# A change to a kernel

A Trainium2 kernel in raw Bass. Each change is traced through the code before it is run; then its result is given, and at the end why.

## The reference

~~~python
import numpy as np
import jax
import jax.numpy as jnp
def _softmax(x, axis=-1):
    return jax.nn.softmax(x, axis=axis)
def _gelu(x):
    return jax.nn.gelu(x, approximate=True)
def _silu(x):
    return jax.nn.silu(x)
def _sigmoid(x):
    return jax.nn.sigmoid(x)
def _layernorm(x, axis=-1, eps=1e-05):
    m = jnp.mean(x, axis=axis, keepdims=True)
    v = jnp.var(x, axis=axis, keepdims=True)
    return (x - m) / jnp.sqrt(v + eps)
def _scatter_add(tgt, idx, src, axis=0):
    return tgt.at[idx].add(src)
def _segment_sum(src, seg, n):
    return jax.ops.segment_sum(src, seg, n)
kernel_name = 'mk_adj_preln_d2_adj_r2_ae166f'
def setup_inputs(seed: int=0):
    np.random.seed(seed)
    _w = jnp.asarray
    def _rec_inputs():
        import jax
        import jax.numpy as jnp
        _gk = jax.random.key(seed)
        x = -0.0002928 + 1 * jax.random.normal(jax.random.fold_in(_gk, 1), (1354, 512), jnp.float32)
        _a = jax.random.bernoulli(jax.random.fold_in(_gk, 2), 0.0118168, (1354, 1354))
        _a = jnp.logical_or(_a, jnp.eye(1354, dtype=bool))
        _af = _a.astype(jnp.float32)
        _af = _af * jax.random.uniform(jax.random.fold_in(_gk, 3), (1354, 1354), jnp.float32, 0.05, 1)
        adj = _af
        return (x, adj)
    x, adj = _rec_inputs()
    def _L0_gnn_setup():
        import jax, jax.numpy as jnp
        import numpy as np
        D_IN, D_ATTN, STEPS = (512, 64, 2)
        P_TOP, TAU, LN_EPS = (0.9, 1.0, 1e-05)
        N = 2048
        def _xavier(key, shape):
            fan_in, fan_out = (shape[0], shape[1])
            lim = jnp.sqrt(6.0 / (fan_in + fan_out))
            return jax.random.uniform(key, shape, jnp.float32, -lim, lim)
        def _adj_from_feats(Xa, W1, W2, W3):
            Q = Xa @ W1
            K = Xa @ W3
            logits = Q @ W2 @ K.T / TAU
            n = logits.shape[1]
            order = jnp.argsort(-logits, axis=1)
            vals = jnp.take_along_axis(logits, order, axis=1)
            probs = jax.nn.softmax(vals, axis=1)
            csum = jnp.cumsum(probs, axis=1)
            k_i = jnp.sum(csum < P_TOP, axis=1) + 1
            keep = jnp.arange(n)[None, :] < k_i[:, None]
            masked_sorted = jnp.where(keep, vals, -jnp.inf)
            rows = jnp.arange(n)[:, None]
            masked = jnp.full_like(logits, -jnp.inf).at[rows, order].set(masked_sorted)
            return jax.nn.softmax(masked, axis=1)
        key = jax.random.key(seed)
        ks = jax.random.split(key, 12)
        X = jax.random.normal(ks[0], (N, D_IN), jnp.float32)
        S = jax.random.uniform(ks[1], (N, N), jnp.float32)
        W1 = _xavier(ks[2], (D_IN, D_ATTN))
        W3 = _xavier(ks[3], (D_IN, D_ATTN))
        W2 = _xavier(ks[4], (D_ATTN, D_ATTN))
        U1_0 = _xavier(ks[5], (D_IN, D_IN))
        U1_1 = _xavier(ks[6], (D_IN, D_IN))
        U2_0 = _xavier(ks[7], (D_IN, D_IN))
        U2_1 = _xavier(ks[8], (D_IN, D_IN))
        gamma = jnp.ones((D_IN,), jnp.float32)
        beta = jnp.zeros((D_IN,), jnp.float32)
        return {'X': X, 'S': S, 'W1': W1, 'W2': W2, 'W3': W3, 'U1_0': U1_0, 'U1_1': U1_1, 'U2_0': U2_0, 'U2_1': U2_1, 'gamma': gamma, 'beta': beta}
    _L0_gnn_all = _L0_gnn_setup()
    _L0_gnn_in = {k: v for k, v in _L0_gnn_all.items() if k in ('W1', 'W2', 'W3', 'U1_0', 'U1_1', 'U2_0', 'U2_1', 'gamma', 'beta')}
    del _L0_gnn_all
    def _L1_gnn_setup():
        import jax, jax.numpy as jnp
        import numpy as np
        N = 4096
        D = 512
        def adjacent_mat(adj):
            adj = adj + jnp.eye(adj.shape[0], dtype=adj.dtype)
            deg = jnp.sum(adj, axis=1)
            dinv = jnp.where(deg > 0, deg ** (-0.5), 0.0).astype(adj.dtype)
            return dinv[:, None] * adj * dinv[None, :]
        key = jax.random.key(seed)
        k1, k2 = jax.random.split(key)
        x = jax.random.normal(k1, (N, D), dtype=jnp.float32)
        Coefficient2 = 1e-08 * jnp.ones((N, N), dtype=jnp.float32)
        A = jax.random.uniform(k2, (N, N), dtype=jnp.float32)
        return {'x': x, 'Coefficient2': Coefficient2, 'A': A}
    _L1_gnn_all = _L1_gnn_setup()
    _L1_gnn_in = {k: v for k, v in _L1_gnn_all.items() if k in ()}
    del _L1_gnn_all
    return {'x': x, 'adj': adj, 'L0_gnn_W1': _L0_gnn_in['W1'], 'L0_gnn_W2': _L0_gnn_in['W2'], 'L0_gnn_W3': _L0_gnn_in['W3'], 'L0_gnn_U1_0': _L0_gnn_in['U1_0'], 'L0_gnn_U1_1': _L0_gnn_in['U1_1'], 'L0_gnn_U2_0': _L0_gnn_in['U2_0'], 'L0_gnn_U2_1': _L0_gnn_in['U2_1'], 'L0_gnn_gamma': _L0_gnn_in['gamma'], 'L0_gnn_beta': _L0_gnn_in['beta']}
def reference(x, adj, L0_gnn_W1, L0_gnn_W2, L0_gnn_W3, L0_gnn_U1_0, L0_gnn_U1_1, L0_gnn_U2_0, L0_gnn_U2_1, L0_gnn_gamma, L0_gnn_beta):
    import jax
    import jax.numpy as jnp
    def _L0_gnn_ref(X, S, W1, W2, W3, U1_0, U1_1, U2_0, U2_1, gamma, beta):
        import jax, jax.numpy as jnp
        import numpy as np
        D_IN, D_ATTN, STEPS = (512, 64, 2)
        P_TOP, TAU, LN_EPS = (0.9, 1.0, 1e-05)
        N = 2048
        def _xavier(key, shape):
            fan_in, fan_out = (shape[0], shape[1])
            lim = jnp.sqrt(6.0 / (fan_in + fan_out))
            return jax.random.uniform(key, shape, jnp.float32, -lim, lim)
        def _adj_from_feats(Xa, W1, W2, W3):
            Q = Xa @ W1
            K = Xa @ W3
            logits = Q @ W2 @ K.T / TAU
            n = logits.shape[1]
            order = jnp.argsort(-logits, axis=1)
            vals = jnp.take_along_axis(logits, order, axis=1)
            probs = jax.nn.softmax(vals, axis=1)
            csum = jnp.cumsum(probs, axis=1)
            k_i = jnp.sum(csum < P_TOP, axis=1) + 1
            keep = jnp.arange(n)[None, :] < k_i[:, None]
            masked_sorted = jnp.where(keep, vals, -jnp.inf)
            rows = jnp.arange(n)[:, None]
            masked = jnp.full_like(logits, -jnp.inf).at[rows, order].set(masked_sorted)
            return jax.nn.softmax(masked, axis=1)
        n = X.shape[0]
        S = S + jnp.eye(n, dtype=X.dtype)
        R = S / jnp.clip(S.sum(axis=1, keepdims=True), 1e-12)
        Z = jnp.zeros_like(X)
        Xf, Xa = (X, X)
        U1s, U2s = ((U1_0, U1_1), (U2_0, U2_1))
        for s in range(STEPS):
            A = _adj_from_feats(Xa, W1, W2, W3)
            Xf = R @ Xf
            Xa = A @ Xa
            Z = Z + (Xf @ U1s[s] + Xa @ U2s[s])
        Y = X + Z
        mu = Y.mean(axis=-1, keepdims=True)
        var = Y.var(axis=-1, keepdims=True)
        return (Y - mu) * jax.lax.rsqrt(var + LN_EPS) * gamma + beta
    def _L1_gnn_ref(x, Coefficient2, A):
        import jax, jax.numpy as jnp
        import numpy as np
        N = 4096
        D = 512
        def adjacent_mat(adj):
            adj = adj + jnp.eye(adj.shape[0], dtype=adj.dtype)
            deg = jnp.sum(adj, axis=1)
            dinv = jnp.where(deg > 0, deg ** (-0.5), 0.0).astype(adj.dtype)
            return dinv[:, None] * adj * dinv[None, :]
        A_c = jax.lax.stop_gradient(A)
        adj = adjacent_mat((A_c + A_c.T) * 0.5)
        y = Coefficient2 @ adj
        y = y @ x
        return y
    h = jnp.maximum(_layernorm(x, axis=-1), 0.0)
    x = x + _L0_gnn_ref(h, adj, L0_gnn_W1, L0_gnn_W2, L0_gnn_W3, L0_gnn_U1_0, L0_gnn_U1_1, L0_gnn_U2_0, L0_gnn_U2_1, L0_gnn_gamma, L0_gnn_beta)
    h = jnp.maximum(_layernorm(x, axis=-1), 0.0)
    x = x + _L1_gnn_ref(h, adj, adj)
    return x
_drawn_inputs = setup_inputs
def setup_inputs(seed=0):
    import zlib
    import numpy as np
    out = dict(_drawn_inputs(seed))
    spreads = {'L0_gnn_gamma': (1.0, 0.2), 'L0_gnn_beta': (0.0, 0.1)}
    factors = {}
    for name, (base, spread) in spreads.items():
        noise = np.random.default_rng([zlib.crc32(name.encode()), seed]).standard_normal(out[name].shape)
        drawn = base * np.exp(spread * noise) if base else spread * noise
        out[name] = jnp.asarray(drawn.astype(out[name].dtype))
    for name, factor in factors.items():
        out[name] = (out[name] * factor).astype(out[name].dtype)
    return out
~~~

## The kernel

This version passes the check below. Parts that the changes do not touch are left out, as marked.

~~~python
from contextlib import ExitStack
import concourse.bass as bass
from concourse import mybir
F32 = mybir.dt.float32
F32R = mybir.dt.float32r
BF16 = mybir.dt.bfloat16
I32 = mybir.dt.int32
U32 = mybir.dt.uint32
ALU = mybir.AluOpType
ACT = mybir.ActivationFunctionType
AX = mybir.AxisListType
RMAX = bass.bass_isa.ReduceOp.max
P = 128
TOP_P = 0.9
LN_EPS = 1e-5
LAYER_EPS = 1e-5
# ... lines 17 to 21 left out
def gnn_kernel(nc, x, adj, w1, w2, w3, u1_0, u1_1, u2_0, u2_1, gamma, beta, out):
    N, D = x.shape
    NT = -(-N // P)
    KB = D // P
    DA = w2.shape[0]
# ... lines 27 to 29 left out
    HALF = KB * D
# ... lines 31 to 37 left out
    def rows(i):
        return P if i < NT - 1 else LAST
# ... lines 40 to 43 left out
    with ctx:
        def sb(name, shape, dt=F32):
            return ctx.enter_context(nc.sbuf_tensor(name, shape, dt))
        def sem(name):
            return ctx.enter_context(nc.semaphore(name))
# ... lines 49 to 58 left out
        E = sb("E", [P, NT * N])
        XA = sb("XA", [P, 2 * NT * D], F32R)
        XB = sb("XB", [P, 2 * NT * D], F32R)
        PAN = sb("PAN", [P, 4 * HALF], F32R)
        AR = sb("AR", [P, 2 * N])
        X = sb("X", [P, 2 * (N + 8)])
        Q = sb("Q", [P, N], F32R)
        TR = sb("TR", [P, 2 * 2 * D], F32R)
        STG = sb("STG", [P, 4 * D])
        ident_r = sb("ident_r", [P, P], F32R)
        ident2_r = sb("ident2_r", [P, P], F32R)
        ident = ident_r[:, :].bitcast(F32)
        state = sb("state", [P, 13 * NT])
        mask = sb("mask", [P, 2 * NT], U32)
        cand = sb("cand", [P, 8])
        take = sb("take", [P, 8])
# ... lines 75 to 81 stand in the diff
            state[:, k * NT:(k + 1) * NT] for k in range(13))
        lo_var, ln_rstd, ln_shift, up_f = nmax, m_hi, t_try, rD
        mean_var = state[:, 2 * NT:4 * NT]
        half_dinv = t_try
        dinv = S
        up, down = mask[:, 0:NT], mask[:, NT:2 * NT]
        def Et(i):
            return E[0:rows(i), i * N:(i + 1) * N]
        def xh(i):
            return E[0:rows(i), i * D:(i + 1) * D]
        def u1_raw(j):
            o = NT * D + j * HALF
            return E[:, o:o + HALF]
# ... lines 95 to 97 left out
        def u1(j, half, k):
            o = (2 * j + half) * HALF + k * D
            return XB[:, o:o + D]
        def ht(i, half):
            o = (i // BT % 2) * 2 * BT * D + half * BT * D
            return XB[:, o:o + BT * D].rearrange("p (k t c) -> p t k c", k=KB, t=BT)[:, i % BT]
        def ht_batch(b, half, k, c):
            o = (b % 2) * 2 * BT * D + half * BT * D + k * BT * P
            return XB[:, o:o + c]
        KO = 4 * HALF
        def keys(half, a, b):
            o = KO + half * N
            return XB[:, o + a:o + b]
        def htl(slot):
            o = KO + slot * 2 * D
            return XB[:, o:o + 2 * D]
        def gst(half, i):
            o = KO + 4 * D + half * D
            return XB[0:rows(i), o:o + D]
# ... lines 117 to 134 left out
        def stg(slot, i=0):
            return STG[0:rows(i), slot * D:(slot + 1) * D]
# ... lines 137 to 143 left out
        BIG = [ctx.enter_context(nc.psum_tensor(f"BIG{k}", [P, 3 * 512], F32)) for k in range(2)]
        ACC = [ctx.enter_context(nc.psum_tensor(f"ACC{k}", [P, 512], F32)) for k in range(2)]
# ... lines 146 to 155 left out
        part_loaded = [sem(f"part_loaded{k}") for k in range(2)]
# ... lines 157 to 185 left out
        u1_high = sem("u1_high")
        u1_low = sem("u1_low")
# ... lines 188 to 203 left out
        product_made = sem("product_made")
        product_read = sem("product_read")
# ... lines 206 to 212 left out
        v_high = sem("v_high")
        v_low = sem("v_low")
        part_made = sem("part_made")
        rg_made = sem("rg_made")
# ... lines 217 to 230 stand in the diff
        both_summed = sem("both_summed")
        y1_made = sem("y1_made")
        y1_high = sem("y1_high")
        y1_low = sem("y1_low")
# ... lines 235 to 239 left out
        taken = sem("taken")
        def uses(i):
            return i // 2 + 1
        def total(slot):
            return (NT - slot + 1) // 2
# ... lines 245 to 258 left out
        def _(sp):
            for i in range(NT):
                sp.dma_start(xh(i), x[span(i), :]).then_inc(x_loaded[i], 16)
                if i == 1:
# ... lines 263 to 266 left out
                    sp.dma_start(stg(2)[0:DA, 0:DA], w2).then_inc(w_loaded, 16)
# ... lines 268 to 435 left out
        def _(pool):
# ... lines 437 to 445 left out
            def link(ins):
                own[0] += 1
                ins.then_inc(pool_own, 1)
                pool.wait_ge(pool_own, own[0])
# ... lines 450 to 465 left out
            def w_low_part(i):
                o = (2 + i % 2) * D
                pool.wait_ge(w_high, i + 1)
                nc.gpsimd.tensor_tensor(nat(XA, 1, i), AR[0:rows(i), o:o + D], nat(XA, 0, i).bitcast(F32),
                                        ALU.subtract).then_inc(w_low, 1)
# ... lines 471 to 484 left out
        def _(act):
            own = [0]
            def link(ins):
                own[0] += 1
                ins.then_inc(act_own, 1)
                act.wait_ge(act_own, own[0])
            act.wait_ge(w1t_turned, 1)
            nc.scalar.copy(STG[0:DA, 3 * D:4 * D], ACC[0][0:DA, :]).then_inc(w1t_copied, 1)
            act.wait_ge(w12_made, 1)
            for which, src in ((0, ACC[1][:, 0:KB * DA]), (1, stg(1)[:, 0:KB * DA])):
                for twin in range(2):
                    last = nc.scalar.copy(
                        wqk(which, 0).rearrange("p (k a) -> p k a", k=KB)[:, :, twin * DA:(twin + 1) * DA],
                        src.rearrange("p (k a) -> p k a", k=KB))
            last.then_inc(wqk_high, 1)
            def ln_roots(b):
                act.wait_ge(ln_var, b + 1)
                g = slice(b * BT, min((b + 1) * BT, NT))
                nc.scalar.activation(m_lo[:, g], lo_var[:, g], ACT.Sqrt).then_inc(ln_root, 1)
            def ht_high_part(i):
# ... lines 505 to 508 left out
                nc.scalar.copy(ht(i, 0), ACC[i % 2][:, :].rearrange("p (k c) -> p k c", k=KB)).then_inc(t_high, 1)
            def batch_high_part(b):
# ... lines 511 to 513 left out
                nc.scalar.copy(Q[:, o:o + c], BIG[b % 2][:, 0:c])
                nc.scalar.copy(keys(0, o, o + c), BIG[b % 2][:, 512:512 + c]).then_inc(qk_high, 1)
            def t_high_part(n):
# ... lines 517 to 521 left out
                nc.scalar.copy(tr(n % 2, 0), ACC[bank(n)][:, :]).then_inc(t_high, 1)
            def qk_high_part(i):
# ... lines 524 to 526 left out
                a = ACC[1]
                nc.scalar.copy(Q[:, o:o + c], a[:, 0:c])
                nc.scalar.copy(keys(0, o, o + c), a[:, P:P + c]).then_inc(qk_high, 1)
            for i in range(NT + 1):
                if i in (0, 3, 7):
                    ln_roots((i + 1) // BT)
                if i < NT:
                    act.wait_ge(ln_scale, i // BT + 1)
                    nc.scalar.activation(xh(i), xh(i), ACT.Relu, bias=ln_shift[0:rows(i), i:i + 1],
                                         scale=ln_rstd[0:rows(i), i:i + 1]).then_inc(h_made, 1)
                    act.wait_ge(h_made, i + 1)
                    nc.scalar.copy(nat(XA, 0, i), xh(i)).then_inc(h_high, 1)
                if i >= 1:
# ... lines 540 to 545 stand in the diff
                act.wait_ge(max_made, NT * s + i + 1)
                R = rows(i)
                nc.scalar.activation(Et(i), BIG[i % 2][0:R, 0:N], ACT.Exp, bias=nmax[0:R, i:i + 1],
                                     accum_out=S[0:R, i:i + 1]).then_inc(exp_made, 1)
            for i in range(NT):
                if i == 0:
                    act.wait_ge(h_stored, 16 * NT)
                    act.wait_ge(h_low, NT)
                    act.wait_ge(turned, NT)
# ... lines 555 to 566 stand in the diff
                if i:
                    act.wait_ge(row_summed, i)
                nc.scalar.activation(X[0:R, N + 8:2 * N + 8], ar(i), ACT.Copy,
                                     accum_out=rowsum[0:R, i:i + 1]).then_inc(row_summed, 1)
            def panel_high_part(p):
                act.wait_ge(panel_turned, p + 1)
                if p >= 2:
                    act.wait_ge(product_made, p - 1)
                if 2 <= p < NT + 2:
                    act.wait_ge(panel_stored[p % 2], 16 * uses(p - 2))
                if p == 2 * NT:
                    act.wait_ge(rg_made, NT)
                nc.scalar.copy(pan(p % 2, 0), BIG[p % 2][:, 0:NW]).then_inc(panel_high, 1)
            def g_high_part(i):
# ... lines 581 to 583 left out
                nc.scalar.copy(gst(0, i), ACC[1][0:rows(i), :]).then_inc(g_high, 1)
            def product_out(p, scale):
                i = p % NT
                act.wait_ge(product_made, p + 1)
                if p >= 2:
                    act.wait_ge(turned, NT + p - 1)
                nc.scalar.activation(stg(2 + p % 2, i), ACC[0][0:rows(i), :], ACT.Copy,
                                     scale=scale[0:rows(i), i:i + 1]).then_inc(product_read, 1)
# ... lines 592 to 606 left out
            for i in range(NT):
# ... lines 608 to 612 left out
                product_out(NT + i, rD)
# ... lines 614 to 617 left out
            def u2_high_part(j):
                act.wait_ge(u2_loaded, 16 * (j + 1))
                if j == 0:
                    act.wait_ge(product_made, 2 * NT)
                    act.wait_ge(qk_made, qk_count(NT - 1))
                nc.scalar.copy(u2(j, 0), AR[:, 0:HALF]).then_inc(u2_high, 1)
            u2_high_part(0)
            for i in range(NT):
                exps(1, i)
                if i == 6:
                    u2_high_part(1)
            for i in range(NT):
                act.wait_ge(v_made, i + 1)
# ... lines 631 to 659 stand in the diff
            panel_high_part(2 * NT)
            for i in range(NT + 4):
                if 0 <= i - 2 < NT:
                    y_norm(i - 2)
                if 0 <= i - 3 < NT:
# ... lines 665 to 674 stand in the diff
                act.wait_ge(product_made, p - 1)
                nc.scalar.copy(pan(p % 2, 0), col2(i)).then_inc(panel_high, 1)
            def y1_part(i):
                act.wait_ge(product_made, 3 * NT + i + 1)
                if i >= 2:
                    act.wait_ge(y1_low, i - 1)
                else:
                    act.wait_ge(x1_stored[i % 2], 16 * total(i % 2))
                    act.wait_ge(x1_stored[1 - i % 2], 16 * total(1 - i % 2))
                R = rows(i)
                nc.scalar.activation(stg(2 + i % 2, i), ACC[(3 * NT + i) % 2][0:R, :], ACT.Copy,
                                     scale=half_dinv[0:R, i:i + 1]).then_inc(product_read, 1)
                act.wait_ge(product_read, 3 * NT + i + 1)
                nc.scalar.copy(nat(XB, 0, i), stg(2 + i % 2, i)).then_inc(y1_high, 1)
# ... lines 689 to 694 left out
        def _(dve):
            own = [0]
            def link(ins):
                own[0] += 1
                ins.then_inc(dve_own, 1)
                dve.wait_ge(dve_own, own[0])
# ... lines 701 to 706 stand in the diff
                nc.vector.memset(X[:, k * (N + 8) + N:(k + 1) * (N + 8)], 0.0)
            nc.vector.memset(ACC[0][:, :], 0.0)
            nc.vector.memset(ACC[1][:, :], 0.0).then_inc(zeroed, 1)
            dve.wait_ge(zeroed, 1)
            dve.wait_ge(ident_made, 1)
            nc.vector.tensor_copy(ident_r[:], draft_ident)
            nc.vector.tensor_scalar(ident2_r[:], draft_ident, 2.0, None, ALU.mult).then_inc(idents_r_made, 1)
            dve.wait_ge(wqk_high, 1)
            for which, src in ((0, ACC[1][:, 0:KB * DA]), (1, stg(1)[:, 0:KB * DA])):
                for twin in range(2):
                    def part(half):
                        return wqk(which, half).rearrange("p (k a) -> p k a", k=KB)[:, :, twin * DA:(twin + 1) * DA]
                    last = nc.vector.tensor_tensor(part(1), src.rearrange("p (k a) -> p k a", k=KB),
                                                   part(0).bitcast(F32), ALU.subtract)
            last.then_inc(wqk_low, 1)
            def inverse_root(out_, a, root, t):
                link(nc.vector.reciprocal(out_, root))
                link(nc.vector.tensor_tensor(t, out_, out_, ALU.mult))
                link(nc.vector.tensor_tensor(t, t, a, ALU.mult))
                link(nc.vector.tensor_scalar(t, t, -0.5, 1.5, ALU.mult, ALU.add))
                link(nc.vector.tensor_tensor(out_, out_, t, ALU.mult))
            def ln_stats(b):
                for i in batch(b):
                    R = rows(i)
                    dve.wait_ge(x_loaded[i], 16)
                    link(nc.vector.bn_stats(small[0:R, 0:6], xh(i)))
                    link(nc.vector.bn_aggr(mean_var[0:R, 2 * i:2 * i + 2], small[0:R, 0:6]))
# ... lines 734 to 736 left out
                nc.vector.tensor_scalar(lo_var[:, g], mv[:, 1, g], LAYER_EPS, None, ALU.add).then_inc(ln_var, 1)
# ... lines 738 to 740 left out
                nc.vector.scalar_tensor_tensor(out=ln_shift[:, g], in0=ln_shift[:, g], scalar=-1.0,
                                               in1=ln_rstd[:, g], op0=ALU.mult, op1=ALU.mult).then_inc(ln_scale, 1)
            def ht_low_part(i):
                dve.wait_ge(t_high, i + 1)
                nc.vector.tensor_tensor(ht(i, 1), ACC[i % 2][:, :].rearrange("p (k c) -> p k c", k=KB),
                                        ht(i, 0).bitcast(F32), ALU.subtract).then_inc(t_low, 1)
            def batch_low_part(b):
# ... lines 748 to 750 left out
                nc.vector.tensor_tensor(Q[DA:P, o:o + c], BIG[b % 2][DA:P, 0:c], Q[DA:P, o:o + c].bitcast(F32),
                                        ALU.subtract)
                nc.vector.tensor_tensor(keys(1, o, o + c), BIG[b % 2][:, 512:512 + c],
                                        keys(0, o, o + c).bitcast(F32), ALU.subtract).then_inc(qk_low, 1)
# ... lines 755 to 766 left out
            def t_low_part(n):
                dve.wait_ge(t_high, n + 1)
                nc.vector.tensor_tensor(tr(n % 2, 1), ACC[bank(n)][:, :], tr(n % 2, 0).bitcast(F32),
                                        ALU.subtract).then_inc(t_low, 1)
            def qk_low_part(i):
                dve.wait_ge(qk_high, qk_count(i))
                o, c = i * P, rows(i)
                a = ACC[1]
                nc.vector.tensor_tensor(Q[DA:P, o:o + c], a[DA:P, 0:c], Q[DA:P, o:o + c].bitcast(F32), ALU.subtract)
                nc.vector.tensor_tensor(keys(1, o, o + c), a[:, P:P + c], keys(0, o, o + c).bitcast(F32),
                                        ALU.subtract).then_inc(qk_low, 1)
            def row_max(s, i):
                dve.wait_ge(logits_made, NT * s + i + 1)
                R = rows(i)
                nc.vector.tensor_reduce(nmax[0:R, i:i + 1], BIG[i % 2][0:R, 0:N], AX.X, ALU.max,
# ... lines 782 to 794 stand in the diff
                                        ALU.subtract).then_inc(panel_low, 1)
            def column_sum(i):
                dve.wait_ge(panel_high, i + 1)
                c = BIG[i % 2][:, 0:NW].rearrange("p (k c) -> p k c", c=P)[:, :, 0:rows(i)]
                if i == 0:
                    link(nc.vector.tensor_reduce(colsum, c, AX.X, ALU.add))
                else:
                    link(nc.vector.tensor_reduce(up_f, c, AX.X, ALU.add))
                    link(nc.vector.tensor_tensor(colsum, colsum, up_f, ALU.add))
            def row_scale(i):
                dve.wait_ge(row_summed, i + 1)
                R = rows(i)
                link(nc.vector.tensor_scalar(rR[0:R, i:i + 1], rowsum[0:R, i:i + 1], 1.0, 1e-12, ALU.add, ALU.max))
                nc.vector.reciprocal(rR[0:R, i:i + 1], rR[0:R, i:i + 1]).then_inc(rR_made, 1)
            def g_low_part(i):
                dve.wait_ge(g_high, i + 1)
                nc.vector.tensor_tensor(gst(1, i), ACC[1][0:rows(i), :], gst(0, i).bitcast(F32),
                                        ALU.subtract).then_inc(g_low, 1)
# ... lines 813 to 821 left out
            def u2_low_part(j):
                dve.wait_ge(u2_high, j + 1)
                nc.vector.tensor_tensor(u2(j, 1), AR[:, 0:HALF], u2(j, 0).bitcast(F32),
                                        ALU.subtract).then_inc(u2_low, 1)
            def v_step(i):
                dve.wait_ge(v_made, i + 1)
                dve.wait_ge(h_loaded[i % 2], 16 * uses(i))
                R = rows(i)
                nc.vector.tensor_tensor(stg(i % 2, i), BIG[i % 2][0:R, 0:D], stg(i % 2, i),
                                        ALU.add).then_inc(part_made, 1)
                dve.wait_ge(v_high, i + 1)
                nc.vector.tensor_tensor(nat(XB, 1, i), BIG[i % 2][0:R, D:2 * D], nat(XB, 0, i).bitcast(F32),
                                        ALU.subtract).then_inc(v_low, 1)
            def rg2_step(i):
                dve.wait_ge(rg_made, i + 1)
                dve.wait_ge(part_loaded[i % 2], 16 * uses(i))
                R = rows(i)
                nc.vector.scalar_tensor_tensor(out=stg(i % 2, i), in0=ACC[i % 2][0:R, :], scalar=rR[0:R, i:i + 1],
                                               in1=stg(i % 2, i), op0=ALU.mult, op1=ALU.add).then_inc(part2_made, 1)
# ... lines 841 to 904 left out
            def choose(s, i):
                R = rows(i)
                p = NT * (1 + s) + i
                if i >= 2 or s:
                    dve.wait_ge(panel_turned, p - 1)
                if i == 1 and s == 0:
                    dve.wait_ge(row_summed, NT)
                nc.vector.tensor_copy(cum[0:R, 0:1], m_hi[0:R, i:i + 1])
                nc.vector.tensor_copy(rD[0:R, i:i + 1], m_hi[0:R, i:i + 1])
                if i == NT - 1:
                    nc.vector.memset(flag[:, 0:1], 0.0)
                link(nc.vector.scalar_tensor_tensor(out=xs(i), in0=Et(i), scalar=hi[0:R, i:i + 1], in1=Et(i),
                                                    op0=ALU.is_le, op1=ALU.mult))
                for _ in range(ROUNDS[s]):
                    round_of_eight(i, link)
                nc.vector.tensor_tensor(flag[0:R, 0:1], cum[0:R, 0:1], T[0:R, i:i + 1],
                                        ALU.is_lt).then_inc(flags_made, 1)
            def drained(ins):
                dve.drain()
            def weigh(s, i):
                R = rows(i)
                dve.wait_ge(flags_joined, NT * s + i + 1)
                short = dve.value_load(flag[0:1, 1:2].bitcast(I32), min_val=0, max_val=2 ** 30)
                with dve.If(short > 0):
                    with dve.Fori(0, MORE_ROUNDS):
                        round_of_eight(i, drained)
                    nc.vector.memset(turn[:, :], 0.0)
                    dve.drain()
                    nc.vector.tensor_tensor(turn[0:R, 0:1], cum[0:R, 0:1], T[0:R, i:i + 1], ALU.is_lt)
                    dve.drain()
                    nc.vector.transpose(turned_flags[:, :], turn[:, :])
                    dve.drain()
                    nc.vector.tensor_reduce(small[:, 1:2], turned_flags[:, :], AX.X, ALU.max)
                    dve.drain()
                    counts = [dve.value_load(small[q:q + 1, 1:2].bitcast(I32), min_val=0, max_val=2 ** 30)
                              for q in range(0, P, 32)]
                    for q in range(4):
                        with dve.If(counts[q] > 0):
                            with dve.Fori(0, ALL_ROUNDS):
                                round_of_eight(i, drained)
                            dve.drain()
                        dve.drain()
                if s == 0:
                    link(nc.vector.reciprocal(rD[0:R, i:i + 1], rD[0:R, i:i + 1]))
                    nc.vector.tensor_tensor(xs(i), Et(i), xs(i), ALU.subtract).then_inc(weights_made, 1)
                else:
                    nc.vector.reciprocal(rD[0:R, i:i + 1], rD[0:R, i:i + 1]).then_inc(taken, 1)
# ... lines 952 to 959 left out
            choose(0, 0)
            rg1_step(NT)
            weigh(0, 0)
            choose(0, 1)
            panel_low_part(NT)
            rg1_step(NT + 1)
            link(nc.vector.tensor_tensor(rowsum, colsum, rowsum, ALU.add))
            link(nc.vector.tensor_scalar(rowsum, rowsum, 0.5, 1.0, ALU.mult, ALU.add))
            for i in range(NT):
                if i + 1 < NT:
                    weigh(0, i + 1)
                if i >= 2:
                    qk_low_part(i - 2)
                if i + 2 < NT:
                    choose(0, i + 2)
# ... lines 975 to 980 left out
            qk_low_part(NT - 1)
            for i in range(NT):
                row_max(1, i)
                if i in (1, 7):
# ... lines 985 to 1000 stand in the diff
            dve.wait_ge(dinv_root, 1)
# ... lines 1002 to 1060 stand in the diff
                dve.wait_ge(row2_loaded[i % 2], 48 * uses(i))
                c = col2(i).rearrange("p (k c) -> p k c", c=P)
                b = BIG[p % 2][:, 0:NW].rearrange("p (k c) -> p k c", c=P)
                R = rows(i)
                nc.vector.tensor_tensor(c[:, 0:NT - 1, 0:R], b[:, 0:NT - 1, 0:R], c[:, 0:NT - 1, 0:R], ALU.add)
                nc.vector.tensor_tensor(c[0:LAST, NT - 1, 0:R], b[0:LAST, NT - 1, 0:R], c[0:LAST, NT - 1, 0:R],
                                        ALU.add).then_inc(both_summed, 1)
                dve.wait_ge(panel_high, p + 1)
                nc.vector.tensor_tensor(pan(p % 2, 1), col2(i), pan(p % 2, 0).bitcast(F32),
                                        ALU.subtract).then_inc(panel_low, 1)
            def y1_low_part(i):
                dve.wait_ge(y1_high, i + 1)
                nc.vector.tensor_tensor(nat(XB, 1, i), stg(2 + i % 2, i), nat(XB, 0, i).bitcast(F32),
                                        ALU.subtract).then_inc(y1_low, 1)
# ... lines 1075 to 1079 left out
            for i in range(NT):
                dve.wait_ge(last_made, i + 1)
                dve.wait_ge(x1_loaded[i % 2], 16 * uses(i))
                nc.vector.tensor_tensor(stg(i % 2, i), ACC[i % 2][0:rows(i), :], stg(i % 2, i),
                                        ALU.add).then_inc(out_made, 1)
        @block.tensor
        def _(pe):
# ... lines 1087 to 1090 left out
            for k in range(KB):
                last = nc.tensor.transpose(ACC[0][0:DA, k * P:(k + 1) * P], stg(0)[:, k * DA:(k + 1) * DA], ident)
            last.then_inc(w1t_turned, 1)
            pe.wait_ge(w1t_copied, 1)
            for k in range(KB):
                last = nc.tensor.matmul(ACC[1][:, k * DA:(k + 1) * DA], STG[0:DA, 3 * D + k * P:3 * D + (k + 1) * P],
                                        stg(2)[0:DA, 0:DA], start=True, stop=True)
            last.then_inc(w12_made, 1)
            pe.wait_ge(wqk_low, 1)
            def turn_tile(n, src, i):
                R = rows(i)
                for k in range(KB):
                    last = nc.tensor.transpose(ACC[bank(n)][:, k * P:k * P + R], src[:, k * P:(k + 1) * P],
                                               ident[0:R, 0:R])
                last.then_inc(turned, 1)
            def project(i, n):
# ... lines 1107 to 1109 left out
                for which in range(2):
                    m = 0
                    for wh, th in PASSES:
                        for k in range(KB):
                            last = nc.tensor.matmul(ACC[1][:, which * P:which * P + c], wqk(which, wh, k),
# ... lines 1115 to 1117 left out
                last.then_inc(qk_made, 1)
            def project_batch(b):
# ... lines 1120 to 1123 left out
                for which in range(2):
                    m = 0
                    for wh, th in PASSES:
                        for k in range(KB):
                            last = nc.tensor.matmul(BIG[b % 2][:, which * 512:which * 512 + c], wqk(which, wh, k),
# ... lines 1129 to 1140 left out
            def logits(s, i):
# ... lines 1142 to 1147 left out
                for a, b in chunks:
                    for half in range(2):
                        last = nc.tensor.matmul(BIG[i % 2][0:R, a:b], Q[:, i * P:i * P + R], keys(half, a, b),
# ... lines 1151 to 1154 left out
            def turn_panel(p, src):
                R = rows(p % NT)
                for k in range(NT):
                    c = rows(k)
                    last = nc.tensor.transpose(BIG[p % 2][0:c, k * P:k * P + R], src[:, k * P:k * P + c],
                                               ident[0:R, 0:R])
                last.then_inc(panel_turned, 1)
            def graph_product(i, slot, rhs, acc, also=None, ready=None):
# ... lines 1163 to 1169 left out
                for k in range(NT):
# ... lines 1171 to 1173 left out
                    for ph, rh in PASSES:
                        last = nc.tensor.matmul(acc[0:R, :], pan(slot, ph)[0:c, k * P:k * P + R], nat(rhs, rh, k),
# ... lines 1176 to 1178 left out
            def g_tile(i):
# ... lines 1180 to 1182 left out
                pe.wait_ge(ht_loaded[i % 2], 16 * uses(i))
                R = rows(i)
                m = 0
                for j in range(2):
                    for th, uh in PASSES:
                        for k in range(KB):
                            o = th * D + k * P
                            lhs = htl(i % 2)[:, o:o + P] if j == 0 else tr(n % 2, th, k)
                            last = nc.tensor.matmul(ACC[1][0:R, :], lhs[:, 0:R], u1(j, uh, k), start=(m == 0),
                                                    stop=(m == 6 * KB - 1))
                            m += 1
                last.then_inc(g_made, 1)
            def panel_of_adj(i):
                pe.wait_ge(adj_loaded[i % 2], 16 * uses(i))
# ... lines 1197 to 1202 left out
            def turn_product(n, i):
                pe.wait_ge(product_read, n - NT + 1)
                turn_tile(n, stg(2 + (n - NT) % 2, i), i)
# ... lines 1206 to 1216 left out
            for i in range(NT):
# ... lines 1218 to 1221 left out
                        pe.wait_ge(g_low, i - 1)
                    turn_product(NT + i - 1, i - 1)
                pe.wait_ge(panel_high, i + 1)
                pe.wait_ge(panel_low, i + 1)
# ... lines 1226 to 1232 stand in the diff
            turn_product(2 * NT - 1, NT - 1)
            panel_of_weights(NT)
            g_tile(NT - 1)
            for i in range(NT):
# ... lines 1237 to 1246 left out
                pe.wait_ge(product_read, NT + i)
                graph_product(i, (NT + i) % 2, XA, ACC[0]).then_inc(product_made, 1)
# ... lines 1249 to 1257 left out
            for i in range(NT):
                R = rows(i)
                pe.wait_ge(xat_loaded[i % 2], 16 * uses(i))
# ... lines 1261 to 1265 left out
                for j in range(2):
                    m = 0
                    for th, uh in PASSES:
                        for k in range(KB):
                            last = nc.tensor.matmul(BIG[i % 2][0:R, j * D:(j + 1) * D], tr(i % 2, th, k)[:, 0:R],
                                                    u2(j, uh, k), start=(m == 0), stop=(m == 3 * KB - 1))
                            m += 1
                last.then_inc(v_made, 1)
            pe.wait_ge(g_loaded, 64)
            pe.wait_ge(product_read, 2 * NT)
            for i in range(NT):
                pe.wait_ge(panel_loaded[i % 2], 16 * uses(i))
                if i >= 2:
                    pe.wait_ge(part2_made, i - 1)
                graph_product(i, i % 2, XA, ACC[i % 2], also=ident_r).then_inc(rg_made, 1)
            panel_of_weights(2 * NT)
            for i in range(NT):
# ... lines 1283 to 1289 left out
                else:
                    pe.wait_ge(product_read, p - 1)
                graph_product(i, p % 2, XB, ACC[i % 2]).then_inc(product_made, 1)
            def panel_of_adj2(i):
                pe.wait_ge(row2_loaded[i % 2], 48 * uses(i))
# ... lines 1295 to 1337 left out
~~~

## The check

Each version is built for the chip and then run in the instruction-level simulator with its race detector on. The run must end, and the outputs must be finite and agree with the reference within bounds. A version can fail by a data race, a semaphore race, a deadlock, NaN or inf, wrong values, a read of memory that it has not written, or a refusal by the build. The simulator fills memory that was never written with NaN and refuses most reads of bytes that still belong to an earlier tile. The race detector takes semaphore waits and drains, with what follows from them, as order. Queue order serves between TensorE's matmuls and transposes, except in the row-tile case below; on another engine it does not order a compute instruction's write after an earlier compute instruction's read, whatever the distance. It also counts as data races, when nothing orders them, two engines on one PSUM bank and 32-partition quadrant, reads included; two matmuls from different row tiles of one tiling mode into one bank and quadrant; and two Pool instructions in which different Q7 cores both read or both write the same 16 partitions, the cores being counted from each operand's start partition. A wait on an engine's compute instruction covers its earlier compute instructions. Most reads of SBUF or PSUM bytes last written under another tensor's name are refused, padding included.

## Change 1, to the kernel above

~~~diff
--- before.py
+++ after.py
@@ -75,7 +75,13 @@
         cum = sb("cum", [P, 9])
         flag = sb("flag", [P, 2])
         small = sb("small", [P, 16])
-        stats = take[:, 0:6]
+        pairs = sb("pairs", [P, 16])
+        variances, root_pair, scale_pair, shift_pair, means, temp_pair = (
+            pairs[:, 2 * k:2 * k + 2] for k in range(6))
+        y_mean_var, x1_mean_var = pairs[:, 12:14], pairs[:, 14:16]
+        mean_vars = pairs[:, 12:16].rearrange("p (a c) -> p a c", c=2)
+        act_scratch = small[:, 15:16]
+        y_bn, x1_bn = small[:, 2:8], small[:, 8:14]
         turn = sb("turn", [P, 32], BF16)
         turned_flags = sb("turned_flags", [P, 32], BF16)
         S, T, lo, hi, m_lo, m_hi, t_try, m_try, nmax, rD, rowsum, colsum, rR = (
@@ -217,14 +223,11 @@
         part2_made = sem("part2_made")
         dinv_root_in = sem("dinv_root_in")
         dinv_root = sem("dinv_root")
-        y_var = sem("y_var")
-        y_root = sem("y_root")
-        y_scale = sem("y_scale")
+        var_made = sem("var_made")
+        root_made = sem("root_made")
+        scales_made = sem("scales_made")
         y_normed = sem("y_normed")
         x1_made = sem("x1_made")
-        x1_var = sem("x1_var")
-        x1_root = sem("x1_root")
-        x1_scale = sem("x1_scale")
         w_normed = sem("w_normed")
         w_high = sem("w_high")
         w_low = sem("w_low")
@@ -540,6 +543,7 @@
                     ht_high_part(i - 1)
                 if i == 2 * BT:
                     batch_high_part(0)
+            nc.scalar.activation(act_scratch, act_scratch, ACT.Exp)
             for b in range(1, NB):
                 batch_high_part(b)
             def exps(s, i):
@@ -555,12 +559,12 @@
                     act.wait_ge(u_loaded, 32)
                     act.wait_ge(ht_stored[0], 32 * len([i for i in range(NT) if i // BT % 2 == 0]))
                     act.wait_ge(ht_stored[1], 32 * len([i for i in range(NT) if i // BT % 2 == 1]))
-                    for j in range(2):
-                        last = nc.scalar.copy(XB[:, 2 * j * HALF:(2 * j + 1) * HALF], u1_raw(j))
-                    last.then_inc(u1_high, 1)
                 if i == u1_first_tile:
-                    act.wait_ge(u1_low, 1)
+                    act.wait_ge(u1_low, 2)
                 exps(0, i)
+                if i in (1, 2):
+                    j = i - 1
+                    nc.scalar.copy(XB[:, 2 * j * HALF:(2 * j + 1) * HALF], u1_raw(j)).then_inc(u1_high, 1)
             def row_sum(i):
                 act.wait_ge(adj_loaded[i % 2], 16 * uses(i))
                 R = rows(i)
@@ -631,29 +635,24 @@
                 nc.scalar.copy(nat(XB, 0, i), BIG[i % 2][0:rows(i), D:2 * D]).then_inc(v_high, 1)
             act.wait_ge(dinv_root_in, 1)
             nc.scalar.activation(colsum, rowsum, ACT.Sqrt).then_inc(dinv_root, 1)
-            def y_root_of(i):
-                act.wait_ge(y_var, i + 1)
-                R = rows(i)
-                nc.scalar.activation(small[0:R, 8:9], small[0:R, 2:3], ACT.Sqrt).then_inc(y_root, 1)
+            def roots(t):
+                act.wait_ge(var_made, t)
+                nc.scalar.activation(root_pair, variances, ACT.Sqrt).then_inc(root_made, 1)
             def y_norm(i):
-                act.wait_ge(y_scale, i + 1)
-                R = rows(i)
-                nc.scalar.activation(stg(i % 2, i), stg(i % 2, i), ACT.Identity, bias=small[0:R, 4:5],
-                                     scale=small[0:R, 3:4]).then_inc(y_normed, 1)
-            def x1_root_of(i):
-                act.wait_ge(x1_var, i + 1)
-                R = rows(i)
-                nc.scalar.activation(small[0:R, 9:10], small[0:R, 12:13], ACT.Sqrt).then_inc(x1_root, 1)
+                act.wait_ge(scales_made, i + 1)
+                R = rows(i)
+                nc.scalar.activation(stg(i % 2, i), stg(i % 2, i), ACT.Identity, bias=shift_pair[0:R, 0:1],
+                                     scale=scale_pair[0:R, 0:1]).then_inc(y_normed, 1)
             def wst(i):
                 o = (2 + i % 2) * D
                 return AR[0:rows(i), o:o + D]
             def w_parts(i):
-                act.wait_ge(x1_scale, i + 1)
+                act.wait_ge(scales_made, i + 2)
                 if i >= 2:
                     act.wait_ge(w_low, i - 1)
                 R = rows(i)
-                nc.scalar.activation(wst(i), stg(2 + i % 2, i), ACT.Relu, bias=small[0:R, 14:15],
-                                     scale=small[0:R, 13:14]).then_inc(w_normed, 1)
+                nc.scalar.activation(wst(i), stg(2 + i % 2, i), ACT.Relu, bias=shift_pair[0:R, 1:2],
+                                     scale=scale_pair[0:R, 1:2]).then_inc(w_normed, 1)
                 act.wait_ge(w_normed, i + 1)
                 act.wait_ge(rg_made, NT)
                 nc.scalar.copy(nat(XA, 0, i), wst(i)).then_inc(w_high, 1)
@@ -665,10 +664,8 @@
                     w_parts(i - 3)
                 if i + 1 < NT:
                     panel_high_part(2 * NT + i + 1)
-                if 0 <= i - 2 < NT:
-                    x1_root_of(i - 2)
-                if 0 <= i - 1 < NT:
-                    y_root_of(i - 1)
+                if 1 <= i <= NT + 1:
+                    roots(i)
             def sum_high_part(p):
                 i = p - 3 * NT
                 act.wait_ge(both_summed, i + 1)
@@ -701,6 +698,7 @@
             nc.vector.memset(state[:, :], 1.0)
             nc.vector.memset(mask[:, :], 0)
             nc.vector.memset(small[:, :], 1.0)
+            nc.vector.memset(pairs[:, :], 1.0)
             nc.vector.memset(flag[:, :], 0.0)
             nc.vector.memset(cum[:, :], 0.0)
             for k in range(2):
@@ -782,13 +780,12 @@
                                         negate=True).then_inc(max_made, 1)
             for i in range(NT):
                 row_max(0, i)
-                if i == 2:
-                    dve.wait_ge(u1_high, 1)
-                    for j in range(2):
-                        o = 2 * j * HALF
-                        last = nc.vector.tensor_tensor(XB[:, o + HALF:o + 2 * HALF], u1_raw(j),
-                                                       XB[:, o:o + HALF].bitcast(F32), ALU.subtract)
-                    last.then_inc(u1_low, 1)
+                if i in (2, 3):
+                    j = i - 2
+                    dve.wait_ge(u1_high, j + 1)
+                    o = 2 * j * HALF
+                    nc.vector.tensor_tensor(XB[:, o + HALF:o + 2 * HALF], u1_raw(j),
+                                            XB[:, o:o + HALF].bitcast(F32), ALU.subtract).then_inc(u1_low, 1)
             def panel_low_part(p):
                 dve.wait_ge(panel_high, p + 1)
                 nc.vector.tensor_tensor(pan(p % 2, 1), BIG[p % 2][:, 0:NW], pan(p % 2, 0).bitcast(F32),
@@ -985,16 +982,20 @@
                     u2_low_part(i // 7)
             evals = NT * (HALVINGS[1] + len(AIMS[1]))
             v_after = [3 + 3 * i for i in range(NT)]
-            rg2_after = [v_after[-1] + 10 + 3 * i for i in range(NT)]
+            rg2_after = [v_after[-1] + 10 + 5 * i for i in range(NT)]
             def between1(n):
                 if n in v_after:
                     v_step(v_after.index(n))
                 if n in rg2_after:
                     rg2_step(rg2_after.index(n))
             search(1, between1)
-            for i in range(NT):
-                if rg2_after[i] >= evals:
-                    rg2_step(i)
+            left = [i for i in range(NT) if rg2_after[i] >= evals]
+            for step in (lambda: choose(1, 0), lambda: weigh(1, 0), lambda: choose(1, 1)):
+                if left:
+                    rg2_step(left.pop(0))
+                step()
+            for i in left:
+                rg2_step(i)
             link(nc.vector.tensor_scalar(up_f, rowsum, 0.0, None, ALU.is_gt))
             link(nc.vector.tensor_scalar(rowsum, rowsum, 1e-30, None, ALU.max))
             nc.vector.tensor_copy(nmax, rowsum).then_inc(dinv_root_in, 1)
@@ -1002,59 +1003,55 @@
             inverse_root(dinv, rowsum, colsum, nmax)
             link(nc.vector.tensor_tensor(dinv, dinv, up_f, ALU.mult))
             link(nc.vector.tensor_scalar(half_dinv, dinv, 0.5, None, ALU.mult))
-            def y_stats(i):
-                R = rows(i)
-                dve.wait_ge(product_made, 2 * NT + i + 1)
-                dve.wait_ge(part_loaded[i % 2], 16 * (total(i % 2) + uses(i)))
-                dve.wait_ge(taken, i + 1)
-                nc.vector.scalar_tensor_tensor(out=stg(i % 2, i), in0=ACC[i % 2][0:R, :], scalar=rD[0:R, i:i + 1],
-                                               in1=stg(i % 2, i), op0=ALU.mult, op1=ALU.add).then_inc(product_read, 1)
-                dve.wait_ge(product_read, 2 * NT + i + 1)
-                link(nc.vector.bn_stats(stats[0:R, :], stg(i % 2, i)))
-                link(nc.vector.bn_aggr(small[0:R, 6:8], stats[0:R, :]))
-                nc.vector.tensor_scalar(small[0:R, 2:3], small[0:R, 7:8], LN_EPS, None, ALU.add).then_inc(y_var, 1)
-            def y_scales(i):
-                R = rows(i)
-                dve.wait_ge(y_root, i + 1)
-                inverse_root(small[0:R, 3:4], small[0:R, 2:3], small[0:R, 8:9], small[0:R, 5:6])
-                nc.vector.scalar_tensor_tensor(out=small[0:R, 4:5], in0=small[0:R, 6:7], scalar=-1.0,
-                                               in1=small[0:R, 3:4], op0=ALU.mult, op1=ALU.mult).then_inc(y_scale, 1)
-            def x1_scales(i):
-                R = rows(i)
-                dve.wait_ge(x1_root, i + 1)
-                if i >= 1:
-                    dve.wait_ge(w_normed, i)
-                inverse_root(small[0:R, 13:14], small[0:R, 12:13], small[0:R, 9:10], small[0:R, 5:6])
-                link(nc.vector.tensor_tensor(small[0:R, 13:14], small[0:R, 13:14], dinv[0:R, i:i + 1], ALU.mult))
-                nc.vector.scalar_tensor_tensor(out=small[0:R, 14:15], in0=small[0:R, 10:11], scalar=-1.0,
-                                               in1=small[0:R, 13:14], op0=ALU.mult, op1=ALU.mult).then_inc(x1_scale, 1)
-            def x1_stats(i):
-                R = rows(i)
-                xt = stg(2 + i % 2, i)
-                dve.wait_ge(x1_made, i + 1)
-                link(nc.vector.bn_stats(stats[0:R, :], xt))
-                link(nc.vector.bn_aggr(small[0:R, 10:12], stats[0:R, :]))
-                nc.vector.tensor_scalar(small[0:R, 12:13], small[0:R, 11:12], LAYER_EPS, None,
-                                        ALU.add).then_inc(x1_var, 1)
-            choose(1, 0)
-            weigh(1, 0)
-            choose(1, 1)
+            def statistics(t):
+                i = t - 2
+                if 0 <= i < NT:
+                    R = rows(i)
+                    dve.wait_ge(x1_made, i + 1)
+                    link(nc.vector.bn_stats(x1_bn[0:R, :], stg(2 + i % 2, i)))
+                i = t - 1
+                if 0 <= i < NT:
+                    R = rows(i)
+                    dve.wait_ge(product_made, 2 * NT + i + 1)
+                    dve.wait_ge(part_loaded[i % 2], 16 * (total(i % 2) + uses(i)))
+                    dve.wait_ge(taken, i + 1)
+                    nc.vector.scalar_tensor_tensor(out=stg(i % 2, i), in0=ACC[i % 2][0:R, :], scalar=rD[0:R, i:i + 1],
+                                                   in1=stg(i % 2, i), op0=ALU.mult, op1=ALU.add).then_inc(product_read, 1)
+                    dve.wait_ge(product_read, 2 * NT + i + 1)
+                    link(nc.vector.bn_stats(y_bn[0:R, :], stg(i % 2, i)))
+                    nc.vector.bn_aggr(y_mean_var[0:R, :], y_bn[0:R, :])
+                i = t - 2
+                if 0 <= i < NT:
+                    R = rows(i)
+                    nc.vector.bn_aggr(x1_mean_var[0:R, :], x1_bn[0:R, :])
+                dve.drain()
+                nc.vector.tensor_copy(means, mean_vars[:, :, 0])
+                nc.vector.tensor_scalar(variances, mean_vars[:, :, 1], LN_EPS, None, ALU.add).then_inc(var_made, 1)
+            def scales(t):
+                dve.wait_ge(root_made, t)
+                if t >= 2:
+                    dve.wait_ge(y_normed, min(t - 1, NT))
+                if t >= 3:
+                    dve.wait_ge(w_normed, t - 2)
+                inverse_root(scale_pair, variances, root_pair, temp_pair)
+                i = t - 2
+                if 0 <= i < NT:
+                    R = rows(i)
+                    link(nc.vector.tensor_tensor(scale_pair[0:R, 1:2], scale_pair[0:R, 1:2], dinv[0:R, i:i + 1], ALU.mult))
+                nc.vector.scalar_tensor_tensor(out=shift_pair, in0=means, scalar=-1.0, in1=scale_pair,
+                                               op0=ALU.mult, op1=ALU.mult).then_inc(scales_made, 1)
             panel_low_part(2 * NT)
             for i in range(NT + 4):
                 if i + 1 < NT:
                     weigh(1, i + 1)
-                if 0 <= i - 2 < NT:
-                    y_scales(i - 2)
-                if 0 <= i - 3 < NT:
-                    x1_scales(i - 3)
+                if 1 <= i - 1 <= NT + 1:
+                    scales(i - 1)
                 if i + 2 < NT:
                     choose(1, i + 2)
                 if i + 1 < NT:
                     panel_low_part(2 * NT + i + 1)
-                if 0 <= i - 2 < NT:
-                    x1_stats(i - 2)
-                if 0 <= i - 1 < NT:
-                    y_stats(i - 1)
+                if 1 <= i <= NT + 1:
+                    statistics(i)
             def both(i):
                 p = 3 * NT + i
                 dve.wait_ge(panel_turned, p + 1)
@@ -1226,7 +1223,7 @@
                 pe.wait_ge(product_read, i) if i else None
                 graph_product(i, i % 2, XA, ACC[0], also=ident_r).then_inc(product_made, 1)
                 if i == 1:
-                    pe.wait_ge(u1_low, 1)
+                    pe.wait_ge(u1_low, 2)
                 if i >= 1:
                     g_tile(i - 1)
             pe.wait_ge(g_low, NT - 1)
~~~

### Trace

1. Hunks in order.
 - `stats` (a slice of `take`) goes. `pairs` [P,16] arrives with six two-column views plus `y_mean_var`, `x1_mean_var` and `mean_vars`. `act_scratch` is `small[:,15:16]`, `y_bn` is `small[:,2:8]`, `x1_bn` is `small[:,8:14]`.
 - Six semaphores give way to `var_made`, `root_made`, `scales_made`.
 - ACT gains an in-place Exp on `act_scratch`.
 - The `u1` high copies move to after `exps(0,1)` and `exps(0,2)`, with one increment each; the `u1_low` waits become 2.
 - ACT `roots(t)` does both square roots; `y_norm` and `w_parts` read pair columns.
 - DVE gains a memset of `pairs`; the `u1` low parts go to tiles 2 and 3.
 - `rg2_after` spacing goes from 3 to 5; leftovers interleave with `choose(1,0)`, `weigh(1,0)`, `choose(1,1)`, which now stand before the `up_f`/`dinv` block.
 - `statistics(t)` and `scales(t)` replace four functions.
 - PE waits `u1_low` 2.

2. `act_scratch`: is column 15 written before ACT reads it? `nc.vector.memset(small[:, :], 1.0)` precedes the `ln_var` increments on DVE, and ACT waits `ln_var` in `ln_roots`. A wait on an engine's compute instruction covers its earlier compute instructions. `y_bn` ends at 8, `x1_bn` at 14, and `weigh` uses column 1, so the printed uses leave column 15 alone. Left-out uses of `small` cannot be checked.

3. The `u1` split. NT=11, D=512, HALF=2048, N=1354. `u1_raw(0)` is E columns 5632..7680 and `u1_raw(1)` is 7680..9728. Could `exps` overwrite them before the copy? Et(3) ends at 4·1354=5416 and Et(4) spans 5416..6770, so the first overlapping tile is 4. The value of `u1_first_tile` is left out; if it is 4, ACT waits `u1_low` 2 there.
 Run: ACT does exps 0, exps 1, copy 0 (`u1_high` 1), exps 2, copy 1 (`u1_high` 2), exps 3, then waits. DVE does row_max 0, 1, 2, waits `u1_high` 1, low part 0, row_max 3, waits `u1_high` 2, low part 1. Copy 1 needs only `max_made` 3, which precedes DVE's wait, and row_max 3 needs logits 3, whose BIG[1] was released by exps 1. There is no cycle. SP's stores from the XB destinations were done by the `ht_stored` waits at i=0, earlier than the copies.

4. `pairs` handshake, trip t. Does `scales(t)` overwrite pair columns still being read? y tile i uses scales t=i+1, x1 tile i uses t=i+2. Before writing, `scales(t)` waits `y_normed` ≥ t-1 (tile t-2 done, the user of scales t-1) and `w_normed` ≥ t-2 (tile t-3 done). At t=12, `min(11, 11)` is 11. These match.
 `variances`: ACT reads them in roots(t); DVE rewrites them in statistics(t+1), after scales(t) waited `root_made` t. `root_pair`: roots(t+1) waits `var_made` t+1, which follows scales(t) on DVE. `means` is read by the last instruction of scales(t) and rewritten in statistics(t+1) only after `dve.drain()`, so that write-after-read is ordered. `mean_vars` is read before `var_made` t, and the next `bn_aggr` comes after `root_made` t.

5. Does that loop deadlock? DVE trip i runs scales(i-1), then statistics(i); ACT trip i runs y_norm(i-2), w_parts(i-3), panel copy, roots(i). y_norm(i-2) needs `scales_made` i-1, made on DVE's trip i; scales(i-1) needs root i-1 and `y_normed` i-2, both from ACT's trip i-1. statistics(i) needs `x1_made` i-1, which follows y_norm(i-2) through unseen code. With i=1, statistics(1) needs only product 23. With i=12, statistics(12) handles only x1 tile 10. It advances.
 LN_EPS equals LAYER_EPS, so the shared addition is right. Rows above LAST on the last tile hold older finite values.

6. Moved `rg2` leftovers. The values of `HALVINGS` and `AIMS` behind `evals` are left out, so the length of `left` is unknown. Can choose or weigh block PE's rg products? choose(1,0) waits `panel_turned` 21 and choose(1,1) waits 22, that is, panels 0..21, turned before the rg products are issued. `part2_made` still increments in tile order. No printed cycle appears.

7. Next, what did `choose` and `weigh` gain by standing before the `up_f` block? Question: does that block write anything they leave behind? The names are `lo_var, ln_rstd, ln_shift, up_f = nmax, m_hi, t_try, rD`. So `up_f` is `rD` itself, all NT columns.
 choose(1,i) writes `nc.vector.tensor_copy(rD[0:R, i:i + 1], m_hi[0:R, i:i + 1])`, and weigh(1,i) replaces it by its reciprocal.

8. New order by values. choose(1,0): rD[:,0] starts as m_hi[:,0]. weigh(1,0): rD[:,0] becomes its reciprocal, `taken` 1. choose(1,1): rD[:,1] starts as m_hi[:,1]. Then `tensor_scalar(up_f, rowsum, 0.0, None, ALU.is_gt)` writes 1.0 over all eleven columns, since `rowsum` has been through `0.5, 1.0, ALU.mult, ALU.add` and is positive.
 Afterwards weigh(1,1) takes the reciprocal of 1.0. choose(1,2) onward set their own columns later, so tiles 2..10 recover. Tiles 0 and 1 do not: nothing rewrites rD[:,0] or rD[:,1] with the mass.

9. Consequence. `statistics(1)` and `statistics(2)` compute ACC·rD + stg with rD=1.0 instead of 1/mass. The exponentials are taken against the row maximum, so the kept mass is at least about 1 and, with a 0.9 nucleus over 1354 keys, generally far larger. The attention term of 256 rows is not normalized, the layer norm over those rows is dominated by it, and x1 and the second graph layer inherit it. The old order wrote `up_f`, used it in `dinv`, and only then ran choose(1,0), so it had no clash.

10. Is the overwrite a race instead? The rD writes of choose and weigh are followed on DVE by linked instructions in choose(1,1), whose waits cover them, before `up_f` is written. ACT's reads of rD for step 0 finished long before (`product_read` feeds later products). The overwrite is ordered, so it is silent. The other state columns the block writes (`nmax`, `rowsum`, S as `dinv`, `t_try` as `half_dinv`) are not read by the printed choose or weigh code, which uses hi, T and m_hi.

11. Weighing. The pair bookkeeping, semaphores and `u1` split close on the printed lines. The clobber of rD for tiles 0 and 1 is certain on every schedule, leaves finite numbers, and stalls nothing. The forecast is that the run ends with wrong values in the output; a race in the left-out lines is the lesser alternative.

Verdict before the run: it gives wrong values (chance of passing: 4 in 100).

### Result

The version gave wrong values.

~~~text
output 0 (1354, 512): relative error 1.338e-01 (under 2e-2 is asked for); farthest at (241, 384): 0.7857010364532471 for 11.103023529052734
~~~

## Trying a fix

Steps 7 to 9 found it: `up_f` is `rD`, so the moved `choose` and `weigh` lose columns 0 and 1. The message's farthest element, row 241, lies in tile 1, whose factor becomes 1.0. The flag needs another column block, and `half_dinv` is overwritten here anyway.

~~~diff
--- before.py
+++ after.py
@@ -997,10 +997,10 @@
             for i in left:
                 rg2_step(i)
-            link(nc.vector.tensor_scalar(up_f, rowsum, 0.0, None, ALU.is_gt))
+            link(nc.vector.tensor_scalar(half_dinv, rowsum, 0.0, None, ALU.is_gt))
             link(nc.vector.tensor_scalar(rowsum, rowsum, 1e-30, None, ALU.max))
             nc.vector.tensor_copy(nmax, rowsum).then_inc(dinv_root_in, 1)
             dve.wait_ge(dinv_root, 1)
             inverse_root(dinv, rowsum, colsum, nmax)
-            link(nc.vector.tensor_tensor(dinv, dinv, up_f, ALU.mult))
+            link(nc.vector.tensor_tensor(dinv, dinv, half_dinv, ALU.mult))
             link(nc.vector.tensor_scalar(half_dinv, dinv, 0.5, None, ALU.mult))
             def statistics(t):
~~~

`rD` now keeps both early columns, and `half_dinv` holds the flag until the linked product with `dinv` has read it; only then is it overwritten with half of `dinv`. The new risk is the earlier write to `t_try`: the search should be finished with it, and waits in `choose` cover earlier DVE reads. Left-out code could still read it, but that is unlikely. No space or semaphore count changes, so a pass is expected. Chance of passing: 93 in 100.

The patched version passed the check.

The pass confirms the block can write `half_dinv` early in the simulated order; the patched version was not run on a chip. It cures the fault: the moved calls stay and no wait is added, so nothing is given up. That the search and other left-out code are done with `t_try` was a guess, which this check bears out. Placing the whole block before the loop over `step`, which restores the earlier order between the block and the moved calls, is another possible mend (not run).

## Why change 1 failed

The alias line `lo_var, ln_rstd, ln_shift, up_f = nmax, m_hi, t_try, rD` decides the case: two names, one memory, so a write through either replaces what the other holds. The rule comes from the code. In the earlier kernel the `up_f` block stood before `choose(1, 0)`, `weigh(1, 0)` and `choose(1, 1)`, and that order protected `rD`. A chip executing the same ordered instructions would lose the same divisors, so it would be harmed too (not run).

The trace in hindsight. Steps 7 and 8 decided it: the alias, then the order traced value by value. Step 9's count of 256 rows fits the run; its sizes for the mass were estimates, and the message does not show them. The result supports step 10's reading that the overwrite is ordered and silent.

Step 2 leaned on left-out uses of `small`, step 3 on the unseen `u1_first_tile`, step 5 on the unseen code for `x1_made`, step 6 on the unseen values of `HALVINGS` and `AIMS` behind `evals`, and step 8 on the left-out `round_of_eight`, which may change `rD` after the copy of `m_hi`; the overwrite replaces the value either way. The patched version keeps all those parts and passed the same check, which settles these doubts for that check. One detail of step 5 is false: `statistics(1)` does not need "only product 23", as it also waits on `part_loaded[0]` and on `taken` 1; the latter comes from `weigh(1, 0)`, earlier on DVE, and the verdict does not change.

To carry over. When calls are moved past a block, resolve every name that the block or the calls write to its underlying slice, aliases included. Then check whether, in the new order, either one overwrites a value that is still to be read, or reads a slice before the value it needs is there.
